# A change to a kernel

A Trainium2 kernel in raw Bass. Each change is traced through the code before it is run; then its result is given, and at the end why.

## The inputs

From the reference program:

~~~python
kernel_name = 'mk_decoder_preln_d1_seqx_r4_7b2e3e'
~~~

The reference program's inputs, by name, type and shape:

~~~text
x: float32 [4, 512, 512]
ctx_512: float32 [4, 1601, 128]
L0_attn_wq: float32 [512, 512]
L0_attn_bq: float32 [512]
L0_attn_wk: float32 [512, 512]
L0_attn_bk: float32 [512]
L0_attn_wv: float32 [512, 512]
L0_attn_bv: float32 [512]
L0_attn_wo: float32 [512, 512]
L0_attn_bo: float32 [512]
L0_xattn_Wq: float32 [512, 512]
L0_xattn_Wkv_expand: float32 [1024, 128]
L0_xattn_Wout: float32 [512, 512]
L0_ffn_proj1: float32 [2048, 512]
L0_ffn_proj1_bias: float32 [2048]
L0_ffn_proj2: float32 [512, 2048]
L0_ffn_proj2_bias: float32 [512]
L0_ffn_gate_w: float32 [512, 8]
~~~

## The kernel

This version passes the check below. Parts that the changes do not touch are left out, as marked.

~~~python
from contextlib import ExitStack
import concourse.bass as bass
from concourse import mybir
F32 = mybir.dt.float32
F32R = mybir.dt.float32r
BF16 = mybir.dt.bfloat16
ALU = mybir.AluOpType
ACT = mybir.ActivationFunctionType
AX = mybir.AxisListType
P = 128
BATCH = 4
SEQ = 512
DIM = 512
HEAD = 32
LATENT = 128
HIDDEN = 2048
KT = DIM // P
GROUPS = 4
HPG = 4
SELF, CROSS = 0, 1
WQ, WK, WV, WO = range(4)
# ... lines 22 to 26 left out
STACK = 3 * HEAD
SCALE = float(HEAD) ** -0.5
EPS = 1e-5
# ... lines 30 to 33 left out
SMALL = 5
DMA = 16
UNITS = 2 * BATCH * GROUPS
FIRST_CROSS = BATCH * GROUPS
LAST = 2 * BATCH - 1
# ... lines 39 to 44 left out
def keys(u, q):
    return (q + 1) * P if layer_of(u) == CROSS else SEQ
T_FILLS = {SELF: [(k, h, 1) for k in range(KT) for h in range(HPG)],
           CROSS: [(k, h, heads) for k, heads in ((0, 1), (1, 1), (2, 2), (3, 4)) for h in range(0, HPG, heads)]}
S_FILLS = {SELF: [(q, h, 1) for h in range(HPG) for q in range(KT)],
           CROSS: [(q, h, heads) for q, heads in ((0, 4), (1, 2), (2, 1), (3, 1)) for h in range(0, HPG, heads)]}
def fills_before(u):
    cross = max(u - FIRST_CROSS, 0)
    return (u - cross) * len(T_FILLS[SELF]) + cross * len(T_FILLS[CROSS])
# ... lines 54 to 56 left out
ADD_HEADS = {SELF: 1, CROSS: 2}
def adds_before(u):
    cross = max(u - FIRST_CROSS, 0)
    return (u - cross) * 2 * HPG + cross * (HPG + HPG // ADD_HEADS[CROSS])
# ... lines 61 to 69 stand in the diff
    SELF: dict(body=(31.0, 17.5, 17.5, 28.5), scores=((0.0, 0.6), (2.6, 0.7), (5.8, 0.9), (9.6, 0.8)),
               values=((6.1, 6.2, 10.3, 14.0), (6.1, 6.2, 10.2, 13.7), (6.1, 6.2, 10.2, 13.7), (6.1, 6.2, 13.9, 14.0)),
               max_first=4.4, q=(0.2, 5.3), k=(4.4, 9.0), rest=8.4, output=5.2),
    CROSS: dict(body=(22.5, 11.5, 11.5, 14.5), scores=((0.0, 0.6), (2.4, 0.6), (5.6, 0.9), (9.0, 0.6)),
                values=((4.6, 5.7, 9.8, 12.3), (4.6, 5.7, 9.8, 12.3), (4.6, 5.7, 9.8, 12.3), (4.6, 5.7, 12.2, 12.3)),
                max_first=4.2, q=(0.2, 4.2), k=(4.2, 6.0), rest=7.7, output=3.6),
}
# ... lines 77 to 83 stand in the diff
    work = []
    for j, (k, h, _) in enumerate(T_FILLS[layer_of(u)]):
        first, step = places["scores"][k]
        work.append((first + h * step, "scores", j, 0))
    work += [(place, "values", k, 0) for k, place in enumerate(places["values"][g])]
    if u + 1 < UNITS:
        first, last = places["max_first"], body
        sizes = [heads * (keys(u + 1, q) + P) for q, _, heads in S_FILLS[layer_of(u + 1)]]
        for j in range(len(sizes)):
            work.append((first + (last - first) * sum(sizes[:j]) / sum(sizes[:-1]), "max", j, 0))
        work.append((body + 1.0, "turn", u + 1, 0))
    else:
        work += spread([("up", i, k) for i in range(2) for k in range(KT)], 1.0, 13.0)
    work.append((body + 2.0, "sums", 0, 0))
    fill = []
    if u + 3 < UNITS:
        work += spread([("Q", u + 3, k) for k in range(KT)], *places["q"])
        fill = [("K", u + 3, k) for k in range(pieces_of("K", u + 3))]
    rest = []
    if g == 0:
        for what, t in (("Wo", 0), ("xT", 0), ("xT", 1), ("Wo", 1), ("xT", 2), ("xT", 3), ("Wo", 2), ("Wo", 3)):
# ... lines 105 to 110 left out
    if rest:
        work += spread(fill, *places["k"])
        work += spread(rest[:-TAIL], places["rest"], body)
        fill = rest[-TAIL:]
# ... lines 115 to 117 left out
    work = sorted((item if len(item) == 4 else (item[0], *item[1]) for item in work), key=lambda item: item[0])
    at = {item[1:]: n for n, item in enumerate(work)}
    assert [item[2] for item in work if item[1] == "values"] == list(range(KT))
    for t in range(KT):
        assert ("V", t, 0) not in at or at["V", t, pieces_of("V", b + 1) - 1] > at["values", t, 0]
    return work
def pieces_of(what, which):
    cross = which >= BATCH if what == "V" else layer_of(which) == CROSS
    return 1 if cross and what != "Q" else KT
def use_of(u, what, which, piece):
    b = u // GROUPS
    if what in ("Q", "K"):
        return (what, which), piece == 0, piece == pieces_of(what, which) - 1
    if what == "V":
        return (what, b + 1, which), piece == 0, piece == pieces_of(what, b + 1) - 1
    if what == "Wo":
        return (what, b - 1, which), piece == 0, piece == GROUPS - 1
# ... lines 135 to 144 stand in the diff
    for place, what, which, piece in PE_ORDER[u]:
        _, _, last = use_of(u, what, which, piece)
        if what in ("scores", "turn"):
# ... lines 148 to 154 stand in the diff
    b, g = divmod(u, GROUPS)
    work = []
    for place, what, which, piece in PE_ORDER[u]:
        _, _, last = use_of(u, what, which, piece)
        if what == "max":
            work.append((place, what, which))
        elif what == "sums":
            work.append((place + 0.2, "divide", 0))
        elif last:
# ... lines 164 to 180 stand in the diff
    return full, {n: i for i, n in enumerate(full)}, {n: i for i, n in enumerate(done)}, {n: i + 1 for i, n in enumerate(high)}
USES, FULL, DONE, HIGHS = bank_uses()
BANK = {name: GENERAL[n % 2] for n, name in enumerate(USES)}
def decoder_layer(nc, x, ctxT, wT, bq, bk, bv, bo, wq2T, wkv2T, wo2T, p1T, b1, p2T, b2, out, scratch):
    x_t = x.rearrange("b (t p) n -> b p t n", p=P)
    out_t = out.rearrange("b (t p) n -> b p t n", p=P)
    ctx = ExitStack()
    with ctx:
        def sem(name):
            return ctx.enter_context(nc.semaphore(name))
        def sb(name, shape, dt, scope=ctx):
            return scope.enter_context(nc.sbuf_tensor(name, shape, dt))
        x_res = sb("x_res", [P, BATCH * KT, DIM], F32)
        xTH = sb("xTH", [P, KT, SEQ], F32R)
        xTL = sb("xTL", [P, KT, SEQ], F32R)
        raw = sb("raw", [P, CHUNK], F32)
        ident = sb("ident", [P, P], F32)
        ones = sb("ones", [P, HEAD], F32)
        identb = sb("identb", [P, P], BF16)
# ... lines 200 to 205 left out
        mhalf = sb("mhalf", [P, KT], F32)
        spare = sb("spare", [P, 1], F32)
        epsc = sb("epsc", [P, KT], F32)
# ... lines 209 to 211 left out
        m_cols = sb("m_cols", [P, KT, STACK + HPG], F32)
        attn = ExitStack()
        WH = sb("WH", [P, 4, KT, DIM], F32R, attn)
        stackQ = sb("stackQ", [P, 2, HPG, SEQ], F32R, attn)
        stackK = sb("stackK", [P, 2, HPG, SEQ], F32R, attn)
        WL = sb("WL", [P, 4, KT, DIM], F32R, attn)
        PT = sb("PT", [P, 8, SEQ], F32, attn)
# ... lines 219 to 221 left out
        V = sb("V", [P, KT, DIM], F32, attn)
        P_sum = sb("P_sum", [P, HPG, SEQ], F32, attn)
# ... lines 224 to 227 left out
        hid = sb("hid", [P, 2, SEQ], F32, ffn)
        hidH = sb("hidH", [P, 2, SEQ], F32R, ffn)
        hidL = sb("hidL", [P, 2, SEQ], F32R, ffn)
# ... lines 231 to 234 left out
        oT = P_sum[:, HPG - 1, :]
        bv_b, bo_b = raw[:, 0:DIM], raw[:, DIM:CHUNK]
        stH, stL = (stage[:, 0, :], stage[:, 2, :]), (stage[:, 1, :], stage[:, 3, :])
# ... lines 238 to 251 stand in the diff
        spare_done = sem("spare_done")
        stats_done = sem("stats_done")
        mv_done = sem("mv_done")
# ... lines 255 to 289 left out
        out_stored = sem("out_stored")
        def G(name):
            return PS[:, BANK[name], :]
# ... lines 293 to 299 stand in the diff
            return x_res[:, bass.ds(row, 1), :].rearrange("p o n -> p (o n)")
        def row_of(b):
            return b % BATCH * KT
# ... lines 303 to 313 left out
        def pieces(buf, split):
            return buf.rearrange("p (k n) -> p k n", k=split) if split else buf
        Q_LAST, K_LAST = ("Q", FIRST_CROSS - 1), ("K", FIRST_CROSS - 1)
        RAW = []
# ... lines 318 to 327 left out
        for j in range(1, BATCH):
            CTX[j] = len(RAW)
            weight(FIRST_CROSS + 4 * (j - 1), 10.0, ctxT[j, :, 0:SEQ], WKV2, ctx_slice(j),
                   Q_LAST if j < 2 else ("K", FIRST_CROSS + 4 * (j - 2) + 3))
        FIRST_CHUNK = len(RAW)
        for i in range(EARLY):
            j = CHUNK_ORDER[i]
            for h, (split, src) in enumerate(chunk_sources(j)):
                unit, places = CHUNK_PLACES[i]
                cols = slice(h * DIM, (h + 1) * DIM)
                RAW.append((unit, places[h], split, src, FH[:, j, cols], FL[:, j, cols],
                            (("Wo", BATCH - 1, KT - 1), ("Q", UNITS - 1), ("K", UNITS - 1))[i // 2]))
        RAW_TOTAL = len(RAW)
        assert RAW == sorted(RAW, key=lambda entry: entry[:2])
        def raws_of(u):
            return [n for n in range(RAW_TOTAL) if RAW[n][0] == u]
# ... lines 344 to 356 stand in the diff
                    sp.dma_start(scratch[int(is_k), u % 2, part],
                                 stage[:, 2 * is_k + part, :].bitcast(F32)).then_inc(stored[int(is_k)], DMA)
            def load_stacks(u):
                par = u % 2
                if u >= 2:
                    sp.wait_ge(t_full, fills_before(u - 1))
                for is_k, stack in ((0, stackQ), (1, stackK)):
                    sp.wait_ge(stored[is_k], (u + 1) * STORED)
                    pair, single = (HEAD, 0) if is_k else (0, 2 * HEAD)
                    sp.dma_start(stack[pair:pair + 2 * HEAD, par, :, :].bitcast(F32),
                                 scratch[is_k, par].rearrange("s r h n -> (s r) h n")).then_inc(stack_in[par], DMA)
                    sp.dma_start(stack[single:single + HEAD, par, :, :].bitcast(F32),
                                 scratch[is_k, par, 0]).then_inc(stack_in[par], DMA)
            for u in range(2):
# ... lines 371 to 376 stand in the diff
                if u + 2 < UNITS:
                    load_stacks(u + 2)
                if u + 3 < UNITS:
                    store_parts(u + 3, False)
                    store_parts(u + 3, True)
            sp.wait_ge(g_full, FULL["Wo", LAST, KT - 1] + 1)
            sp.dma_start(b2_b[:, :], b2).then_inc(b2_loaded, DMA)
            for i in range(EARLY, CHUNKS):
                if i == EARLY + 1:
                    sp.wait_ge(raw_split, RAW_TOTAL)
                elif i > EARLY + 1:
                    sp.wait_ge(fw_ready, i - 1 - EARLY)
                for h, (split, src) in enumerate(chunk_sources(CHUNK_ORDER[i])):
                    sp.dma_start(pieces(fraw(i)[:, h * DIM:(h + 1) * DIM], split), src).then_inc(fw_loaded[i % 2], DMA)
            with sp.Fori(0, BATCH - 1) as b:
                sp.wait_ge(y_done, b * KT + KT)
                sp.dma_start(out_t[bass.ds(b, 1)].rearrange("o p t n -> (o p) t n"),
                             x_res[:, bass.ds(b * KT, KT), :]).then_inc(out_stored, DMA)
            for t in range(KT):
                row = (BATCH - 1) * KT + t
                sp.wait_ge(y_done, row + 1)
                sp.dma_start(out_t[BATCH - 1, :, t, :], x_res[:, row, :]).then_inc(out_stored, DMA)
# ... lines 399 to 429 stand in the diff
                pool.wait_ge(veps_done, b + 1)
                pool.tensor_tensor(rstd[:, :], veps[:, :], mhalf[:, :], ALU.pow).then_inc(rstd_done, 1)
            def add_bo(b, t):
# ... lines 433 to 435 left out
            def load_raw(n):
# ... lines 437 to 439 left out
                pool.dma_start(pieces(half(n), split), src).then_inc(raw_loaded[n % 2], DMA)
            def low_raw(n):
                _, _, _, _, high, low, _ = RAW[n]
                pool.wait_ge(raw_high, n + 1)
                pool.tensor_tensor(low, half(n), high.bitcast(F32), ALU.subtract).then_inc(raw_split, 1)
                if n + 2 < RAW_TOTAL:
                    load_raw(n + 2)
            def low_output(u):
                pool.wait_ge(oH_done, u + 1)
                pool.tensor_tensor(oTL[:, u % GROUPS, :], oT[:, :], oTH[:, u % GROUPS, :].bitcast(F32),
                                   ALU.subtract).then_inc(oL_done, 1)
            def add_probabilities(u, k, h):
                heads = ADD_HEADS[layer_of(u)] if k == 2 else 1
                pool.wait_ge(p_ready, fills_until(u, k, h + heads - 1))
                if k == 1:
                    if h == HPG - 1 and u:
                        pool.wait_ge(oL_done, u)
                    pool.tensor_tensor(P_sum[:, h, :], PT[:, h, :], PT[:, 4 + h, :], ALU.add).then_inc(p_added, 1)
                else:
                    if h == 0:
                        pool.wait_ge(p_added, adds_until(u, 1, HPG - 1))
                    q0 = queries(u, k)
# ... lines 462 to 467 stand in the diff
            for u in range(UNITS):
                b, g = divmod(u, GROUPS)
                if u == FIRST_CROSS:
                    pool.wait_ge(p_used, FIRST_CROSS * KT)
                    pool.memset(PT[:, 4:8, 0:P], 0.0).then_inc(zeroed, 1)
# ... lines 473 to 476 left out
                for h in range(HPG):
# ... lines 478 to 480 left out
                for h in range(0, HPG, ADD_HEADS[layer_of(u)]):
# ... lines 482 to 484 left out
                if u == FIRST_RAW - 1:
                    pool.wait_ge(g_done, DONE["V", BATCH - 1, KT - 1] + 1)
# ... lines 487 to 503 left out
            pool.wait_ge(b2_loaded, DMA)
            for t in range(KT):
                pool.wait_ge(xn_done, 2 * BATCH * KT + t + 1)
                pool.tensor_tensor(x_res[:, t, :], x_res[:, t, :], b2_b[:, :], ALU.add).then_inc(b2_added, 1)
# ... lines 508 to 510 left out
        def _(act):
            for dst, src in ((bqc[:, :], bq), (bkc[:, :], bk), (bv_b, bv), (bo_b, bo), (b1c[:, :], b1)):
                act.dma_start(dst, src).then_inc(small_loaded, DMA)
            def high_weight(m, buf):
                act.wait_ge(w_loaded[m], DMA)
                for k in range(KT):
                    nc.scalar.activation(WH[:, m, k, :], buf[:, k, :], ACT.Copy).then_inc(wH_ready, 1)
            def high_xT(b, t):
                name = "xT", b, t
                act.wait_ge(g_full, FULL[name] + 1)
                nc.scalar.activation(xTH[:, :, t * P:(t + 1) * P],
                                     G(name).rearrange("p (k n) -> p k n", k=KT), ACT.Copy).then_inc(g_high, 1)
            def high_QK(u, is_k):
                name = "QK"[is_k], u
                act.wait_ge(g_full, FULL[name] + 1)
                if u:
                    act.wait_ge(stored[int(is_k)], u * STORED)
                if layer_of(u) == SELF:
                    bias = (bkc if is_k else bqc)[:, u % GROUPS:u % GROUPS + 1]
                    nc.scalar.activation(stH[is_k], G(name), ACT.Identity, bias=bias).then_inc(g_high, 1)
                else:
                    nc.scalar.activation(stH[is_k], G(name), ACT.Copy).then_inc(g_high, 1)
# ... lines 533 to 538 left out
            def high_raw(n):
                _, _, _, _, high, _, last = RAW[n]
                act.wait_ge(g_full, FULL[last] + 1)
                act.wait_ge(raw_loaded[n % 2], DMA * (n // 2 + 1))
                nc.scalar.activation(high, half(n), ACT.Copy).then_inc(raw_high, 1)
            def copy_max(u):
                act.wait_ge(m_full, u + 1)
                rows = PS[STACK:STACK + HPG, S_BANK, :].unsqueeze(1).broadcast_to([HPG, 2, SEQ])
                for h in (0, 2):
                    nc.scalar.activation(stackQ[STACK:STACK + HPG, u % 2, h:h + 2, :], rows, ACT.Copy).then_inc(m_copied, 1)
            def exponentials(u, i):
# ... lines 550 to 556 left out
                n = fills_before(u) + i
                act.wait_ge(t_full, n + 1)
                q0, slot = queries(u, k), (4 * k + h) % 8
                width = SEQ - q0
# ... lines 561 to 569 stand in the diff
            high_weight(WV, V)
# ... lines 571 to 583 stand in the diff
                        exponentials(u, which)
                    elif what == "output":
                        high_output(which)
                    elif what == "raw":
                        high_raw(which)
                    elif what == "turn":
                        copy_max(which)
                    elif what == "xT":
                        high_xT(b + 1, which)
                    else:
                        high_QK(which, what == "K")
# ... lines 595 to 605 left out
            def high_chunk(i):
                act.wait_ge(fw_loaded[i % 2], DMA * 2 * ((i - EARLY) // 2 + 1))
                nc.scalar.activation(FH[:, CHUNK_ORDER[i], :], fraw(i), ACT.Copy).then_inc(fwH_ready, 1)
            for i in range(CHUNKS):
                if i == 2:
                    high_output(UNITS - 1)
                if i == FIRST_UPS:
                    act.wait_ge(g_full, FULL["Wo", LAST, KT - 1] + 1)
# ... lines 614 to 626 left out
        def _(pe):
# ... lines 628 to 642 left out
            def project_QK(u, is_k, pieces=range(KT)):
                name = "QK"[is_k], u
                b, g = divmod(u, GROUPS)
                cross = layer_of(u) == CROSS
                small = cross and is_k
                m = WQ2 if cross else WK if is_k else WQ
                cols = slice(g * P, (g + 1) * P)
                if 0 in pieces:
                    take_bank(name)
                    if g == 0:
                        pe.wait_ge(g_done, DONE["xT", b, KT - 1] + 1)
                        if small:
                            pe.wait_ge(raw_split, CTX[b - BATCH] + 1)
                        elif u == FIRST_CROSS:
                            pe.wait_ge(raw_split, KT)
                if small:
                    at = ctx_slice(b - BATCH)
                    product(G(name), WH[:, WKV2, 0, cols], WL[:, WKV2, 0, cols],
                            WH[:, WKV2, at, :], WL[:, WKV2, at, :], True, True).then_inc(g_full, 1)
                    return
                for k in pieces:
                    mm = product(G(name), WH[:, m, k, cols], WL[:, m, k, cols], xTH[:, k, :], xTL[:, k, :],
                                 k == 0, k == KT - 1)
                if KT - 1 in pieces:
                    mm.then_inc(g_full, 1)
            def project_V(b, t, pieces=range(KT)):
                name = "V", b, t
                rows = slice(t * P, (t + 1) * P)
                if 0 in pieces:
                    take_bank(name)
                if b >= BATCH:
                    at = ctx_slice(b - BATCH)
                    product(G(name), WH[:, WKV2, at, rows], WL[:, WKV2, at, rows],
                            WH[:, WKV2, 1, :], WL[:, WKV2, 1, :], True, True).then_inc(g_full, 1)
                    return
                for k in pieces:
                    mm = product(G(name), xTH[:, k, rows], xTL[:, k, rows], WH[:, WV, k, :], WL[:, WV, k, :],
                                 k == 0, k == KT - 1)
                if KT - 1 in pieces:
                    mm.then_inc(g_full, 1)
            def project_out(b, t, pieces=range(GROUPS)):
                name = "Wo", b, t
                rows = slice(t * P, (t + 1) * P)
                m = WO if b < BATCH else WO2
# ... lines 687 to 693 stand in the diff
                    mm = product(G(name), oTH[:, g, rows], oTL[:, g, rows], WH[:, m, g, :], WL[:, m, g, :],
                                 g == 0, g == GROUPS - 1)
                if GROUPS - 1 in pieces:
                    mm.then_inc(g_full, 1)
            def scores_for_max(u, i):
                par = u % 2
                q, h, heads = S_FILLS[layer_of(u)][i]
                m = fills_before(u) + i
                if i == 0:
                    pe.wait_ge(stack_in[par], STACKED * (u // 2 + 1))
                if m >= 2:
                    pe.wait_ge(s_done, m - 1)
                if i == 0 and u:
                    pe.wait_ge(m_copied, 2 * u)
                n = keys(u, q)
                dst = PS[:, S_BANK + m % 2, 0:heads * n].rearrange("p (h n) -> p h n", h=heads)
                cross = layer_of(u) == CROSS
                for a in range(heads):
                    mm = nc.tensor.matmul(dst[:, a, :], stackQ[0:STACK, par, h + a, q * P:(q + 1) * P],
                                          stackK[0:STACK, par, h + a, 0:n], start=a == 0, stop=not cross)
                if cross:
                    mm = nc.tensor.matmul(dst[:, :, n - P:n], identb[:, :],
                                          mask_qk[:, :].unsqueeze(1).broadcast_to([P, heads, P]), start=False, stop=True)
                mm.then_inc(s_full, 1)
            def scores(u, i):
                par = u % 2
# ... lines 720 to 738 left out
            def transpose_max(u):
                pe.wait_ge(s_done, fills_before(u + 1))
                for q in range(KT):
                    mm = nc.tensor.transpose(PS[0:STACK + HPG, S_BANK, q * P:(q + 1) * P], m_cols[:, q, :], ident[:, :])
                mm.then_inc(m_full, 1)
# ... lines 744 to 748 left out
            def weigh_values(u, k):
                b, g = divmod(u, GROUPS)
                if g == 0:
                    pe.wait_ge(g_done, DONE["V", b, k] + 1)
                if k == 0 and u:
                    pe.wait_ge(o_done, u)
                pe.wait_ge(p_ready, fills_until(u, k, HPG - 1))
# ... lines 756 to 766 left out
            def transpose_f(b, t):
                if isinstance(b, int) and b == 1 and t < 2:
                    pe.wait_ge(g_done, DONE["Wo", LAST, KT - 1] + 1)
# ... lines 770 to 775 left out
            def up(b, i, pieces=range(KT)):
                j = CHUNK_ORDER[i]
                first = isinstance(b, int) and b == 0
                for k in pieces:
                    if k == 0:
# ... lines 781 to 784 left out
                        if first and i == 0:
                            pe.wait_ge(g_done, DONE["xT", 2 * BATCH, KT - 1] + 1)
                        if not first and i == 0:
                            pe.wait_ge(f_done, b * KT)
                        if first and i == 2:
                            pe.wait_ge(p_ready, fills_before(UNITS))
# ... lines 791 to 797 left out
            def down(b, i):
# ... lines 799 to 803 left out
                    pe.wait_ge(y_done, b * KT)
                for t in range(KT):
                    rows = slice(t * P, (t + 1) * P)
# ... lines 807 to 833 stand in the diff
                        scores(u, which)
                    elif what == "max":
                        scores_for_max(u + 1, which)
# ... lines 837 to 840 left out
                    elif what == "turn":
                        transpose_max(which)
                    elif what in ("Q", "K"):
                        project_QK(which, what == "K", (piece,))
                    elif what == "V":
                        project_V(b + 1, which, (piece,))
                    elif what == "Wo":
                        project_out(b - 1, which, (piece,))
                    elif what == "xT":
# ... lines 850 to 875 left out
        def _(dve):
            def low_weight(m, buf, k):
                dve.wait_ge(wH_ready, m * KT + k + 1)
                nc.vector.tensor_tensor(WL[:, m, k, :], buf[:, k, :], WH[:, m, k, :].bitcast(F32),
                                        ALU.subtract).then_inc(w_ready, 1)
            def norm_stats(t, first_row):
                nc.vector.bn_stats(stats[:, t, :], residual(first_row + t)).then_inc(stats_done, 1)
            def norm_aggregate(b):
                dve.wait_ge(stats_done, b * KT + KT)
                nc.vector.memset(spare[:, :], 0.0).then_inc(spare_done, 1)
                for t in range(KT):
                    nc.vector.bn_aggr(mv[:, t, :], stats[:, t, :]).then_inc(mv_done, 1)
            def norm_moments(b, first_row):
# ... lines 889 to 894 stand in the diff
                if isinstance(b, int) and 0 < b <= 2 * BATCH and t >= 2:
                    dve.wait_ge(g_full, FULL["xT", b, t - 2] + 1)
                if isinstance(b, int) and 0 < b <= 2 * BATCH and t == 0:
                    u = (b - 1) * GROUPS
                    dve.wait_ge(p_used, KT * u + 3)
                    dve.wait_ge(p_added, adds_until(u, 2, 1))
                nc.vector.tensor_scalar(xn(b, t), residual(first_row + t), mv[:, t, 0:1], rstd[:, t:t + 1],
                                        ALU.subtract, ALU.mult).then_inc(xn_done, 1)
            def low_xT(b, t):
                name = "xT", b, t
                dve.wait_ge(g_high, HIGHS[name])
                nc.vector.tensor_tensor(xTL[:, :, t * P:(t + 1) * P], G(name).rearrange("p (k n) -> p k n", k=KT),
                                        xTH[:, :, t * P:(t + 1) * P].bitcast(F32), ALU.subtract).then_inc(g_done, 1)
            def low_QK(u, is_k):
                name = "QK"[is_k], u
                dve.wait_ge(g_high, HIGHS[name])
                if layer_of(u) == SELF:
                    bias = (bkc if is_k else bqc)[:, u % GROUPS:u % GROUPS + 1]
                    nc.vector.scalar_tensor_tensor(out=stL[is_k], in0=G(name), scalar=bias, in1=stH[is_k].bitcast(F32),
                                                   op0=ALU.add, op1=ALU.subtract).then_inc(g_done, 1)
                else:
                    nc.vector.tensor_tensor(stL[is_k], G(name), stH[is_k].bitcast(F32), ALU.subtract).then_inc(g_done, 1)
            def take_V(b, t):
                name = "V", b, t
                dve.wait_ge(g_full, FULL[name] + 1)
                if b < BATCH:
                    nc.vector.tensor_tensor(V[:, t, :], G(name), bv_b, ALU.add).then_inc(g_done, 1)
                else:
                    nc.vector.tensor_copy(V[:, t, :], G(name)).then_inc(g_done, 1)
            def add_residual(b, t):
# ... lines 925 to 928 left out
                tile = residual(row_of(b) + t)
                nc.vector.tensor_tensor(tile, tile, G(name), ALU.add).then_inc(g_done, 1)
            def maximum(u, i):
                q, h, heads = S_FILLS[layer_of(u)][i]
                m = fills_before(u) + i
                n = keys(u, q)
                dve.wait_ge(s_full, m + 1)
                nc.vector.tensor_reduce(m_cols[:, q, STACK + h:STACK + h + heads],
                                        PS[:, S_BANK + m % 2, 0:heads * n].rearrange("p (h n) -> p h n", h=heads),
                                        AX.X, ALU.max).then_inc(s_done, 1)
            def divide(u):
                dve.wait_ge(p_used, KT * (u + 1))
                if u:
                    dve.wait_ge(oL_done, u)
# ... lines 943 to 984 stand in the diff
                    elif what == "divide":
                        divide(u)
# ... lines 987 to 992 stand in the diff
                    elif what == "xT":
                        low_xT(b + 1, which)
                    elif what == "V":
                        take_V(b + 1, which)
                    elif what == "Wo":
# ... lines 998 to 1003 stand in the diff
                nc.vector.tensor_tensor(FL[:, j, :], fraw(i), FH[:, j, :].bitcast(F32),
                                        ALU.subtract).then_inc(fw_ready, 1)
            def low_fT(b, t):
                dve.wait_ge(f_high, b * KT + (t + 1 - KT))
                nc.vector.tensor_tensor(xTL[:, :, t * P:(t + 1) * P], F(t).rearrange("p (k n) -> p k n", k=KT),
                                        xTH[:, :, t * P:(t + 1) * P].bitcast(F32), ALU.subtract).then_inc(f_done, 1)
            def split_hidden(b, i):
# ... lines 1011 to 1015 left out
                nc.vector.tensor_tensor(hidL[:, i % 2, :], hid[:, i % 2, :], hidH[:, i % 2, :].bitcast(F32),
                                        ALU.subtract).then_inc(h_ready, 1)
# ... lines 1018 to 1051 left out
def kernel(**inputs):
# ... lines 1053 to 1055 left out
    def rows(name):
# ... lines 1057 to 1090 left out
~~~

## The check

Each version is built for the chip and then run in the instruction-level simulator with its race detector on. The run must end, and the outputs must be finite and agree with the reference within bounds. A version can fail by a data race, a semaphore race, a deadlock, NaN or inf, wrong values, a read of memory that it has not written, or a refusal by the build. The simulator fills memory that was never written with NaN and refuses most reads of bytes that still belong to an earlier tile.

## Change 1, to the kernel above

~~~diff
--- before.py
+++ after.py
@@ -61,9 +61,11 @@
 def adds_until(u, k, h):
     return adds_before(u) + (h + 1 if k == 1 else HPG + h // ADD_HEADS[layer_of(u)] + 1)
 GENERAL = [6, 7]
+FIRST_PIECES, AFTER_TURN = (0.5, 16.8), 3
 T_BANKS = [2, 3]
 TAIL = 1
 FIRST_RAW = 12
+CONSTS = 13
 CHUNK_PLACES = [(25, (10.0, 12.0)), (26, (10.0, 12.0)), (28, (7.0, 10.0)), (28, (16.0, 20.0)), (29, (10.0, 12.0)),
                 (30, (10.0, 12.0))]
 PLACES = {
@@ -77,7 +79,15 @@
 def spread(items, first, last):
     step = (last - first) / max(len(items), 1)
     return [(first + (i + 0.5) * step, item) for i, item in enumerate(items)]
+def first_order():
+    pieces = [(what, which, k) for what, which in (("K", 1), ("V", 2), ("V", 3), ("Q", 2), ("K", 2)) for k in range(KT)]
+    work = spread(pieces[:-AFTER_TURN], *FIRST_PIECES) + [(19.0, item) for item in pieces[-AFTER_TURN:]]
+    work = [(place, *item) for place, item in work] + [(17.0, "turn", 0, 0)]
+    work += [(float(j), "max", j, 0) for j in range(len(S_FILLS[SELF]))]
+    return sorted(work, key=lambda item: item[0])
 def pe_order(u):
+    if u < 0:
+        return first_order()
     b, g = divmod(u, GROUPS)
     places = PLACES[layer_of(u)]
     body = places["body"][g]
@@ -135,10 +145,9 @@
     if what == "xT":
         return (what, b + 1, which), True, True
     return None, False, False
-PROLOGUE = [("xT", 0, t) for t in range(KT)] + [("Q", 0), ("K", 0), ("V", 0, 0), ("V", 0, 1), ("Q", 1), ("K", 1),
-                                                ("V", 0, 2), ("V", 0, 3), ("Q", 2), ("K", 2)]
+PROLOGUE = [("xT", 0, t) for t in range(KT)] + [("Q", 0), ("K", 0), ("V", 0, 0), ("V", 0, 1), ("Q", 1)]
 EPILOGUE = [("Wo", LAST, t) for t in range(KT)]
-PE_ORDER = [pe_order(u) for u in range(UNITS)]
+PE_ORDER = {u: pe_order(u) for u in range(-1, UNITS)}
 def act_order(u):
     places = PLACES[layer_of(u)]
     work = []
@@ -148,7 +157,7 @@
             work.append((place, what, which))
         elif last and what in ("Q", "K", "xT"):
             work.append((place + 0.2, what, which))
-    if u:
+    if u > 0:
         work.append((places["output"], "output", u - 1))
     return sorted(work, key=lambda item: item[0])
 def dve_order(u):
@@ -164,17 +173,17 @@
             work.append((place + (0.9 if what in ("Q", "K", "xT") else 0.3), what, which))
         if what == "xT":
             work.append((place - (2.5 if which < 2 else 1.5), "norm", which))
-    if g == GROUPS - 1 and b < LAST:
+    if u >= 0 and g == GROUPS - 1 and b < LAST:
         work += [(6.0 + t, "stats", t) for t in range(KT)] + [(6.0 + KT, "moments", 0)]
     return sorted(work, key=lambda item: item[0])
-ACT_ORDER = [act_order(u) for u in range(UNITS)]
-DVE_ORDER = [dve_order(u) for u in range(UNITS)]
+ACT_ORDER = {u: act_order(u) for u in range(-1, UNITS)}
+DVE_ORDER = {u: dve_order(u) for u in range(-1, UNITS)}
 def bank_uses():
-    full = PROLOGUE + [use_of(u, *item[1:])[0] for u in range(UNITS) for item in PE_ORDER[u]
+    full = PROLOGUE + [use_of(u, *item[1:])[0] for u in range(-1, UNITS) for item in PE_ORDER[u]
                        if use_of(u, *item[1:])[2]] + EPILOGUE
-    done = PROLOGUE + [use_of(u, *item[1:], 0)[0] for u in range(UNITS) for item in DVE_ORDER[u]
+    done = PROLOGUE + [use_of(u, *item[1:], 0)[0] for u in range(-1, UNITS) for item in DVE_ORDER[u]
                        if use_of(u, *item[1:], 0)[0] is not None] + EPILOGUE
-    high = PROLOGUE + [use_of(u, *item[1:], 0)[0] for u in range(UNITS) for item in ACT_ORDER[u]
+    high = PROLOGUE + [use_of(u, *item[1:], 0)[0] for u in range(-1, UNITS) for item in ACT_ORDER[u]
                        if use_of(u, *item[1:], 0)[0] is not None]
     high = [name for name in high if name[0] in ("xT", "Q", "K")]
     assert len(full) == len(done) == len(set(full)) and set(full) == set(done)
@@ -238,14 +247,16 @@
         PS = ctx.enter_context(nc.psum_tensor("PS", [P, 8, 512], F32))
         S_BANK, T_BANK, O_BANK, R_BANK, G_BANK = 0, 2, 4, 5, 6
         ACC_BANK, H_BANK = 0, 4
-        x_loaded = sem("x_loaded")
-        x_rest_loaded = sem("x_rest_loaded")
+        x_loaded = [sem("x_loaded0"), sem("x_loaded1")]
+        x_rest_loaded = [sem(f"x_rest_loaded{b}") for b in range(1, BATCH)]
         stored = [sem("q_stored"), sem("k_stored")]
         small_loaded = sem("small_loaded")
         w_loaded = [sem(f"w_loaded{m}") for m in range(4)]
         consts = sem("consts")
         wH_ready = sem("wH_ready")
         w_ready = sem("w_ready")
+        wqo_ready = sem("wqo_ready")
+        ident_ready = sem("ident_ready")
         raw_loaded = [sem("raw_loaded0"), sem("raw_loaded1")]
         raw_high = sem("raw_high")
         raw_split = sem("raw_split")
@@ -293,7 +304,7 @@
         def xn(b, t):
             if not isinstance(b, int) or b > 2 * BATCH:
                 return xnf[:, t % 2, :]
-            return P_sum[:, t % 2, :] if b == 0 else PT[:, t % 2, :]
+            return P_sum[:, t, :] if b == 0 else PT[:, t % 2, :]
         def F(t):
             return PS[:, G_BANK + t % 2, :]
         def residual(row):
@@ -344,13 +355,12 @@
         block = ctx.enter_context(nc.Block())
         @block.sync
         def _(sp):
-            sp.dma_start(x_res[:, 0:KT, :], x_t[0]).then_inc(x_loaded, DMA)
+            for t in (0, 2):
+                sp.dma_start(x_res[:, t:t + 2, :], x_t[0, :, t:t + 2, :]).then_inc(x_loaded[t // 2], DMA)
             for m, buf in ((WQ, PT[:, 0:4, :]), (WK, PT[:, 4:8, :]), (WV, V[:, :, :])):
                 sp.dma_start(buf, wT[m].rearrange("(k p) n -> p k n", p=P)).then_inc(w_loaded[m], DMA)
-            sp.wait_ge(w_ready, KT)
+            sp.wait_ge(wqo_ready, KT)
             sp.dma_start(PT[:, 0:4, :], wT[WO].rearrange("(k p) n -> p k n", p=P)).then_inc(w_loaded[WO], DMA)
-            sp.dma_start(x_res[:, KT:BATCH * KT, :].rearrange("p (b t) n -> p b t n", b=BATCH - 1),
-                         x.rearrange("b (t p) n -> p b t n", p=P)[:, 1:BATCH]).then_inc(x_rest_loaded, DMA)
             def store_parts(u, is_k):
                 sp.wait_ge(g_done, DONE["QK"[is_k], u] + 1)
                 for part in range(2):
@@ -371,6 +381,8 @@
                 store_parts(u, False)
                 store_parts(u, True)
                 load_stacks(u)
+                for b in (1,) if u == 0 else range(2, BATCH):
+                    sp.dma_start(x_res[:, b * KT:(b + 1) * KT, :], x_t[b]).then_inc(x_rest_loaded[b - 1], DMA)
             store_parts(2, False)
             store_parts(2, True)
             for u in range(UNITS):
@@ -399,31 +411,37 @@
             sp.wait_ge(out_stored, DMA * (BATCH - 1 + KT))
         @block.gpsimd
         def _(pool):
-            pool.memset(ident[:, :], 0.0).then_inc(consts, 1)
+            pool.memset(ident[:, :], 0.0).then_inc(ident_ready, 1)
+            pool.wait_ge(ident_ready, 1)
+            pool.affine_select(out=ident[:, :], in_=ident[:, :], compare_op=ALU.not_equal, fill=1.0,
+                               base=0, pattern=[[-1, P]], channel_multiplier=1).then_inc(ident_ready, 1)
+            pool.memset(mhalf[:, :], -0.5).then_inc(consts, 1)
+            pool.memset(epsc[:, :], EPS).then_inc(consts, 1)
+            pool.memset(ones[:, :], 1.0).then_inc(consts, 1)
             pool.memset(identb[:, :], 0.0).then_inc(consts, 1)
             pool.memset(mask_qk[:, :], 0.0).then_inc(consts, 1)
             pool.memset(mask_kq[:, :], 0.0).then_inc(consts, 1)
-            pool.memset(mhalf[:, :], -0.5).then_inc(consts, 1)
-            pool.memset(epsc[:, :], EPS).then_inc(consts, 1)
-            pool.memset(ones[:, :], 1.0).then_inc(consts, 1)
-            pool.wait_ge(consts, 7)
-            pool.memset(m_cols[:, :, :], 0.0).then_inc(consts, 1)
-            pool.wait_ge(consts, 8)
-            pool.memset(stackK[STACK:STACK + HPG, :, :, :].bitcast(F32), 0.0).then_inc(consts, 1)
-            pool.wait_ge(consts, 9)
-            for par in range(2):
-                rows = stackK[STACK:STACK + HPG, par, :, :]
-                pool.wait_ge(consts, 9 + par)
-                pool.affine_select(out=rows, in_=rows.bitcast(F32), compare_op=ALU.not_equal, fill=-1.0,
-                                   base=0, pattern=[[-1, HPG], [0, SEQ]], channel_multiplier=1).then_inc(consts, 1)
-            pool.wait_ge(consts, 11)
-            for t in (ident, identb):
-                pool.affine_select(out=t[:, :], in_=t[:, :], compare_op=ALU.not_equal, fill=1.0,
-                                   base=0, pattern=[[-1, P]], channel_multiplier=1).then_inc(consts, 1)
+            pool.wait_ge(consts, 6)
+            pool.affine_select(out=identb[:, :], in_=identb[:, :], compare_op=ALU.not_equal, fill=1.0,
+                               base=0, pattern=[[-1, P]], channel_multiplier=1).then_inc(consts, 1)
             pool.affine_select(out=mask_qk[:, :], in_=mask_qk[:, :], compare_op=ALU.is_ge, fill=MASKED,
                                base=0, pattern=[[-1, P]], channel_multiplier=1).then_inc(consts, 1)
             pool.affine_select(out=mask_kq[:, :], in_=mask_kq[:, :], compare_op=ALU.is_ge, fill=MASKED,
                                base=0, pattern=[[1, P]], channel_multiplier=-1).then_inc(consts, 1)
+            def later_consts():
+                pool.memset(m_cols[:, :, :], 0.0).then_inc(consts, 1)
+                pool.wait_ge(consts, CONSTS - 3)
+                pool.memset(stackK[STACK:STACK + HPG, :, :, :].bitcast(F32), 0.0).then_inc(consts, 1)
+                for par in range(2):
+                    rows = stackK[STACK:STACK + HPG, par, :, :]
+                    pool.wait_ge(consts, CONSTS - 2 + par)
+                    pool.affine_select(out=rows, in_=rows.bitcast(F32), compare_op=ALU.not_equal, fill=-1.0,
+                                       base=0, pattern=[[-1, HPG], [0, SEQ]], channel_multiplier=1).then_inc(consts, 1)
+                pool.wait_ge(consts, CONSTS)
+            def low_weight(m, buf, k):
+                pool.wait_ge(wH_ready, m * KT + k + 1)
+                pool.tensor_tensor(WL[:, m, k, :], buf[:, k, :], WH[:, m, k, :].bitcast(F32),
+                                   ALU.subtract).then_inc(wqo_ready, 1)
             def root(b):
                 pool.wait_ge(mv_done, b * KT + KT)
                 pool.tensor_tensor(veps[:, :], mv[:, :, 1], epsc[:, :], ALU.add).then_inc(veps_done, 1)
@@ -462,6 +480,11 @@
                     sums = P_sum[:, h:h + heads, q0:SEQ]
                     pool.tensor_tensor(sums, sums, PT[:, h:h + heads, q0:SEQ], ALU.add).then_inc(p_added, 1)
             root(0)
+            for k in range(KT):
+                low_weight(WQ, PT[:, 0:4, :], k)
+            later_consts()
+            for k in range(KT):
+                low_weight(WO, PT[:, 0:4, :], k)
             pool.wait_ge(small_loaded, DMA * SMALL)
             for t in range(KT):
                 add_bo(0, t)
@@ -561,9 +584,11 @@
                 nc.scalar.activation(PT[:, slot:slot + heads, q0:SEQ],
                                      PS[:, T_BANK + n % 2, 0:heads * width].rearrange("p (h n) -> p h n", h=heads),
                                      ACT.Exp, scale=SCALE).then_inc(p_ready, 1)
+            high_xT(0, 0)
+            high_xT(0, 1)
             high_weight(WQ, PT[:, 0:4, :])
-            for t in range(KT):
-                high_xT(0, t)
+            high_xT(0, 2)
+            high_xT(0, 3)
             high_weight(WK, PT[:, 4:8, :])
             act.wait_ge(small_loaded, DMA * SMALL)
             high_QK(0, False)
@@ -571,13 +596,10 @@
             high_QK(0, True)
             high_weight(WO, PT[:, 0:4, :])
             high_QK(1, False)
-            high_QK(1, True)
-            copy_max(0)
-            high_QK(2, False)
-            high_QK(2, True)
-            act.wait_ge(w_ready, 4 * KT)
-            for u in range(UNITS):
+            for u in range(-1, UNITS):
                 b = u // GROUPS
+                if u == 0:
+                    act.wait_ge(wqo_ready, 2 * KT)
                 raws = [(RAW[n][1], "raw", n) for n in raws_of(u)]
                 for _, what, which in sorted(ACT_ORDER[u] + raws, key=lambda item: item[0]):
                     if what == "scores":
@@ -687,7 +709,7 @@
                 if 0 in pieces:
                     take_bank(name)
                     if b == 0 and t == 0:
-                        pe.wait_ge(w_ready, 4 * KT)
+                        pe.wait_ge(wqo_ready, 2 * KT)
                     if t == 0:
                         pe.wait_ge(oL_done, (b + 1) * GROUPS)
                 for g in pieces:
@@ -807,27 +829,20 @@
                     mm = product(PS[:, ACC_BANK + t, :], hidH[:, i % 2, rows], hidL[:, i % 2, rows],
                                  FH[:, j, DIM:CHUNK], FL[:, j, DIM:CHUNK], i == 0, i == CHUNKS - 1)
                 mm.then_inc(h_used, 1)
-            pe.wait_ge(consts, 15)
+            pe.wait_ge(ident_ready, 2)
             for t in range(KT):
                 transpose_x(0, t)
+            for k in range(KT):
+                pe.wait_ge(wqo_ready, k + 1)
+                project_QK(0, False, (k,))
             pe.wait_ge(w_ready, KT)
-            project_QK(0, False)
+            project_QK(0, True)
             pe.wait_ge(w_ready, 2 * KT)
-            project_QK(0, True)
-            pe.wait_ge(w_ready, 3 * KT)
             project_V(0, 0)
             project_V(0, 1)
             project_QK(1, False)
-            for h in range(HPG):
-                for i in range(KT * h, KT * h + KT):
-                    scores_for_max(0, i)
-                project_QK(1, True, (h,))
-            transpose_max(0)
-            project_V(0, 2)
-            project_V(0, 3)
-            project_QK(2, False)
-            project_QK(2, True)
-            for u in range(UNITS):
+            pe.wait_ge(consts, CONSTS)
+            for u in range(-1, UNITS):
                 b = u // GROUPS
                 for _, what, which, piece in PE_ORDER[u]:
                     if what == "scores":
@@ -889,6 +904,12 @@
                 for t in range(KT):
                     norm_stats(t, first_row)
                 norm_aggregate(b)
+            def first_moments():
+                for t in range(KT):
+                    if t % 2 == 0:
+                        dve.wait_ge(x_loaded[t // 2], DMA)
+                    norm_stats(t, 0)
+                norm_aggregate(0)
             def normed(b, t, first_row):
                 if t == 0:
                     dve.wait_ge(rstd_done, b + 1)
@@ -943,42 +964,8 @@
                 nc.vector.reciprocal(oT[:, :], PS[:, R_BANK, :]).then_inc(r_done, 1)
                 dve.wait_ge(r_done, u + 1)
                 nc.vector.tensor_tensor(oT[:, :], PS[:, O_BANK, :], oT[:, :], ALU.mult).then_inc(o_done, 1)
-            dve.wait_ge(x_loaded, DMA)
-            norm_moments(0, 0)
-            normed(0, 0, 0)
-            normed(0, 1, 0)
-            for k in range(KT):
-                low_weight(WQ, PT[:, 0:4, :], k)
-            low_xT(0, 0)
-            normed(0, 2, 0)
-            low_xT(0, 1)
-            normed(0, 3, 0)
-            low_xT(0, 2)
-            low_xT(0, 3)
-            for k in range(KT):
-                low_weight(WK, PT[:, 4:8, :], k)
-            dve.wait_ge(small_loaded, DMA * SMALL)
-            low_QK(0, False)
-            for k in range(KT):
-                low_weight(WV, V, k)
-            low_QK(0, True)
-            take_V(0, 0)
-            take_V(0, 1)
-            for k in range(KT):
-                low_weight(WO, PT[:, 0:4, :], k)
-            low_QK(1, False)
-            for i in range(HPG * KT):
-                maximum(0, i)
-            low_QK(1, True)
-            take_V(0, 2)
-            take_V(0, 3)
-            low_QK(2, False)
-            low_QK(2, True)
-            for u in range(UNITS):
+            def in_unit(u):
                 b = u // GROUPS
-                if u == 0:
-                    dve.wait_ge(x_rest_loaded, DMA)
-                    norm_moments(1, row_of(1))
                 for _, what, which in DVE_ORDER[u]:
                     if what == "max":
                         maximum(u + 1, which)
@@ -987,6 +974,8 @@
                     elif what == "norm":
                         normed(b + 1, which, row_of(b + 1))
                     elif what == "stats":
+                        if b + 2 < BATCH:
+                            dve.wait_ge(x_rest_loaded[b + 1], DMA)
                         norm_stats(which, row_of(b + 2))
                     elif what == "moments":
                         norm_aggregate(b + 2)
@@ -998,6 +987,27 @@
                         add_residual(b - 1, which)
                     else:
                         low_QK(which, what == "K")
+            first_moments()
+            for t in range(KT):
+                normed(0, t, 0)
+            for t in range(KT):
+                low_xT(0, t)
+            for k in range(KT):
+                low_weight(WK, PT[:, 4:8, :], k)
+            dve.wait_ge(small_loaded, DMA * SMALL)
+            low_QK(0, False)
+            for k in range(KT):
+                low_weight(WV, V, k)
+            low_QK(0, True)
+            take_V(0, 0)
+            take_V(0, 1)
+            low_QK(1, False)
+            in_unit(-1)
+            for u in range(UNITS):
+                if u == 0:
+                    dve.wait_ge(x_rest_loaded[0], DMA)
+                    norm_moments(1, row_of(1))
+                in_unit(u)
             def low_chunk(i):
                 dve.wait_ge(fwH_ready, i + 1 - EARLY)
                 j = CHUNK_ORDER[i]
~~~

### Trace

1. Hunks in order.
 - Constants: `FIRST_PIECES`, `AFTER_TURN`, `CONSTS = 13`.
 - `first_order()` gives unit -1 its own PE list.
 - `PROLOGUE` shrinks to end at `("Q", 1)`; the three orders become dicts over -1..UNITS-1; "output" and "stats" are guarded for u = -1; `bank_uses` runs from -1.
 - `x_loaded` becomes 2 semaphores and `x_rest_loaded` 3; `wqo_ready` and `ident_ready` are new.
 - `xn(0, t)` uses `P_sum[:, t, :]`, four slots.
 - SP: x[0] in two halves, the Wo load gated on `wqo_ready`, the other x batches after `load_stacks`.
 - Pool: constants reordered, `later_consts`, low parts of WQ and WO.
 - ACT: two `high_xT` before WQ, the loop from -1, the wait `wqo_ready, 2 * KT` at u = 0.
 - PE: prologue waits, Q0 piecewise, the loop from -1; `project_out` wait changed.
 - DVE: `first_moments`, `in_unit`, WQ and WO low parts removed.

2. Unit -1 lists. There are 20 pieces (K1, V2, V3, Q2, K2); 17 are spread over 0.5 to 16.8 with step 0.959. K1 runs 0.98 to 3.86, V2 4.81 to 7.69, V3 8.65 to 11.53, Q2 12.5 to 15.36, K2 piece 0 at 16.32, "turn" at 17.0, K2 pieces 1 to 3 at 19.0. Max j sits at j, 0..15. With b = -1 // 4 = -1, `project_V(b + 1, ...)` and `use_of` both name ("V", 0, t), and `scores_for_max(u + 1, which)` is unit 0. Tuples have four fields, as `for place, what, which, piece` needs. `act_order(-1)` indexes `PLACES[layer_of(u)]`; the body of `layer_of` is left out, and only a definition that sends -1 outside SELF and CROSS would break there.

3. Do the bank names keep one order on every engine? PE: xT0-3, Q0, K0, V0, V1, Q1, K1, V2, V3, Q2, K2, on banks 6,7 alternating. DVE: four `low_xT`, Q0, K0, V0, V1, Q1, then `in_unit(-1)`: K1 at 4.76, V2 at 7.99, V3 at 11.83, Q2 at 16.26, K2 at 19.9. ACT: xT0-3, Q0, K0, Q1, K1 (4.06), Q2 (15.56), turn (17.0), K2 (19.2). All agree with `PROLOGUE` plus the unit lists, so FULL, DONE and HIGHS count what really happens. Names never interleave two open accumulations in one bank.

4. Could unit -1 lock up? PE max 0 waits `stack_in[0]`; SP's `load_stacks(0)` needs Q0 and K0 done, both on DVE before `in_unit(-1)`. Ahead of that SP waits `wqo_ready, KT`, from Pool after `root(0)`, which needs only mv_done. ACT's K1 waits `stored[1]` at one round, from `store_parts(0, True)`. V3 on bank 7 needs K1 done: DVE takes it after max 4, which PE issued before V3. Q2 on ACT waits `stored[0]` at two rounds: Q1's store, gated on Q1 done. Turn waits `s_done` of 16; DVE's max 15 precedes its Q2, and Q2's ACT half precedes `copy_max(0)`. K2 piece 0 needs V3, done at 11.83. K2 on ACT needs K1's store, already possible. No cycle appears. `take_bank`'s body is left out; its names are unchanged in sequence.

5. Constants. `consts`: mhalf, epsc, ones, identb, mask_qk, mask_kq make 6; Pool waits 6; three affine_selects make 9; m_cols makes 10, and `CONSTS - 3` is 10; the stackK memset makes 11, waited as `CONSTS - 2`; par 0 makes 12, par 1 waits 12 and makes 13. Each wait equals everything issued so far, so no different increment meets it early. The Trainium skill, on the GPSIMD page, says consecutive Pool instructions are no barrier between the Q7 cores; every in-place select here has a wait on its memset. `ident_ready` goes 1, wait, 2; PE waits 2 before transposing. `epsc` and `mhalf` are covered by the wait on 6 ahead of `root(0)`. PE's `pe.wait_ge(consts, CONSTS)` precedes the masks, ones, m_cols and stackK rows 96..99. DVE writes m_cols only after `s_full`, which follows that wait.

6. Weight low parts. `wH_ready` order on ACT is WQ, WK, WV, WO, matching m*KT+k+1. Pool raises `wqo_ready` to 4 for WQ, to 8 for WO. DVE raises `w_ready` to 4 for WK, 8 for WV; PE waits KT before K0 and 2*KT before V. Q0 piece k waits k+1. The Pool operands are all SBUF, with the same dtypes as `low_raw`; legal.
 Does the Wo load into `PT[:, 0:4]` overrun WQ readers? `wqo_ready >= 4` means Pool has read all four, each after ACT's copy. Closed.

7. PT[:, 4:8] is the raw WK buffer, read by DVE. The removed `act.wait_ge(w_ready, 4 * KT)` used to order it before the exponentials; the new wait names only Pool's semaphore. Is there another chain? ACT's `high_QK(0, True)` waits `FULL["K", 0] + 1`; PE issues K0 only after `pe.wait_ge(w_ready, KT)`, that is after all DVE reads of WK. So ACT reaches `exponentials` after them. PT[:, 0:4] is held by `act.wait_ge(wqo_ready, 2 * KT)`. V's raw bytes are read before V0 by DVE; `take_V` waits V0's g_full, which PE raises after `w_ready` of 8. Held.

8. xn in P_sum: `normed(0, 2)` formerly reused slot 0 behind `low_xT(0, 0)`; with four slots no reuse occurs. P_sum has HPG = 4 slots of 512, so t = 3 fits. The next writer is Pool's k == 1 add, after `p_ready`; ACT waited xT 3's g_full before any exponential, so PE's transposes have read the slots. `oT` aliases slot 3 and is written after p_used. `transpose_x` is left out, but it cannot hardcode a slot if it calls `xn`.

9. x loads. Halves t = 0,1 and 2,3: waits at t = 0 and 2 on semaphores 0 and 1, 16 each. Batch 1 uses index 0, waited at u == 0. "stats" with b = 0 reads batch 2 and waits index 1; with b = 1 reads batch 3, index 2; b = 2 onward reads rows already rewritten, no load. Each semaphore carries one DMA, so the shared-count trap in the Trainium skill's DMA page does not arise. The loads follow load_stacks(0) and (1), and nothing before them needs batches 1 to 3. `add_bo`'s wait is left out.

10. PSUM S banks. Max m uses bank m % 2 and waits s_done m-1. `transpose_max(0)` waits 16 and rewrites bank 0; `scores_for_max(1, 0)` waits m_copied 2, which ACT raises in unit -1. Pool's WO low part waits ACT's `high_weight(WO)`, which follows K0 and needs nothing later from Pool. `project_out` at b == 0 waits 8. Removed `w_ready, 3 * KT` and `4 * KT` waits leave no printed waiter above 8.

11. Weighing. Nothing printed fails. The riskiest new access is the exponentials' write over PT[:, 4:8] without a direct wait on DVE; `pe.wait_ge(w_ready, KT)` ahead of `project_QK(0, True)` closes it through g_full. The remaining doubt lies in left-out lines: `layer_of(-1)`, `take_bank`, `transpose_x`, `add_bo`. The forecast is a pass.

Verdict before the run: it passes the check (chance of passing: 87 in 100).

### Result

The version passed the check.

## Why change 1 passed

A near version failed with a data race:

~~~text
RaceCondition: Serialization hazard (Pool instruction with Q7 core 6 writing SBUF partitions 96-111 then Pool instruction with Q7 core 0 writing SBUF partitions 96-111): the earlier instruction is Pool instruction #23 and engine Pool is only synchronized with Pool instructions through #17 when the current instruction issues; two Q7 cores both reading, or both writing, the same 16 SBUF partitions at the same time can corrupt data and hang the Pool engine (seen on trn2 hardware). Make the Pool engine wait for the earlier instruction's completion before it issues the current one.
Earlier instruction:
[cut]
~~~

From that version to this one (the hunks that bear on the fault; 9 others are left out):

~~~diff
--- before.py
+++ after.py
@@ -431,4 +431,5 @@
             def later_consts():
                 pool.memset(m_cols[:, :, :], 0.0).then_inc(consts, 1)
+                pool.wait_ge(consts, CONSTS - 3)
                 pool.memset(stackK[STACK:STACK + HPG, :, :, :].bitcast(F32), 0.0).then_inc(consts, 1)
                 for par in range(2):
@@ -437,4 +438,5 @@
                     pool.affine_select(out=rows, in_=rows.bitcast(F32), compare_op=ALU.not_equal, fill=-1.0,
                                        base=0, pattern=[[-1, HPG], [0, SEQ]], channel_multiplier=1).then_inc(consts, 1)
+                pool.wait_ge(consts, CONSTS)
             def low_weight(m, buf, k):
                 pool.wait_ge(wH_ready, m * KT + k + 1)
~~~

The place most easily broken is `later_consts`. `pool.memset(m_cols[:, :, :], 0.0)` starts at partition 0, so Q7 core 6 writes partitions 96-111; the `stackK[STACK:STACK + HPG, ...]` memset starts at 96, so core 0 writes 96-99. The rule, stated by the message, is that two cores must not both write the same 16 partitions at once. The GPSIMD page adds that consecutive Pool instructions are no barrier between cores.

Here `pool.wait_ge(consts, CONSTS - 3)` waits for 10, the count once the `m_cols` memset completes, before core 0 writes. The near version lacks that line, and its message names core 6 then core 0, the order of these operands. The pair is likely `m_cols` then `stackK`; the instruction text is cut, so #23 could instead be one of the WQ `low_weight` writes, also start 0.

The second added line, `pool.wait_ge(consts, CONSTS)`, covers the reverse order: the last `affine_select` from 96, then `low_weight(WO, ...)` from 0. Dropping only that one was not run. In the earlier kernel `pool.wait_ge(consts, 8)` and `pool.wait_ge(consts, 11)` stood in those places.

On a chip. No chip run of this version is shown, and a pass in the simulator leaves that open.

The trace in hindsight. The forecast was right. Step 5 decided it: it counted the `consts` values 10, 11, 12 and 13 correctly, without mentioning Pool's own wait on 13, and cited the missing barrier between cores, but used it for selects following their memsets. It did not name the overlap at partitions 96-111 between operands starting at 0 and at 96, and step 11 put the risk at `PT[:, 4:8]`. Step 4 is false at "which needs only mv_done": `root` also has `pool.wait_ge(veps_done, b + 1)`, met by its own add, so the conclusion stands. The pass settles, for the simulator, the doubts over left-out `layer_of(-1)`, `take_bank`, `transpose_x` and `add_bo`, on which steps 2, 4, 8 and 9 partly rested.

To carry over. When Pool setup code is reordered, compare the start partitions of neighbouring Pool operands as well as their buffers: where a start-0 write and a start-96 write touch the same 16 partitions, look for a completion wait between them, in both directions.
